# A change to a kernel

A Trainium2 kernel in raw Bass. Each change is traced through the code before it is run; then its result is given, and at the end why.

## The inputs

The reference program's inputs, by name, type and shape:

~~~text
L0_attn_x: float32 [16, 1024, 256]
L0_attn_W_qkv: float32 [256, 768]
L0_attn_b_qkv: float32 [768]
L0_attn_W_proj: float32 [256, 256]
L0_attn_b_proj: float32 [256]
L0_ffn_W_r: float32 [256, 256]
L0_ffn_W_k: float32 [256, 256]
L0_ffn_W_v: float32 [256, 256]
L0_ffn_mu_r: float32 [256]
L0_ffn_mu_k: float32 [256]
~~~

## The kernel

This version passes the check below.

~~~python
from contextlib import ExitStack
import numpy as np
import concourse.bass as bass
import concourse.mybir as mybir
F32 = mybir.dt.float32
BF16 = mybir.dt.bfloat16
ALU = mybir.AluOpType
ACT = mybir.ActivationFunctionType
P = 128
B, T, C = 16, 1024, 256
H, HS = 16, 16
EPS = 1e-5
CC = C // P
TT = T // P
CH = 256
CT = CH // P
NCH = T // CH
G = 4
NG = H // G
QC = 512
NQC = T // QC
KQ = QC // P
TERMS_Q = (0, 0, 0, 1, 1, 2)
TERMS_K = (0, 1, 2, 0, 1, 0)
NT = len(TERMS_Q)
KR = NT * HS
NP = 3
VW = HS + 1
VPAD = 32 - VW
NEG = -1e30
SCALE = HS ** -0.5
class Event:
    def __init__(self, sem, value, time=0.0):
        self.sem, self.value, self.time = sem, value, time
class Counter:
    def __init__(self, sem):
        self.sem, self.value, self.time = sem, 0, 0.0
    def bump(self, by, time):
        self.value += by
        self.time = time
        return Event(self, self.value, time)
    def now(self):
        return Event(self, self.value, self.time)
class Queue:
    def __init__(self, fixed, per, hop):
        self.ops, self.reached = [], {}
        self.fixed, self.per, self.hop, self.time = fixed, per, hop, 0.0
    def wait(self, *events):
        for e in events:
            if e is not None:
                self.time = max(self.time, e.time)
                if self.reached.get(e.sem, 0) < e.value:
                    self.reached[e.sem] = e.value
                    self.ops.append(lambda eng, s=e.sem.sem, v=e.value: eng.wait_ge(s, v))
    def do(self, make, after=(), sig=None, by=1, size=512):
        self.wait(*after)
        self.time += self.fixed + self.per * size
        if sig is None:
            self.ops.append(make)
            return None
        self.ops.append(lambda eng, s=sig.sem: make(eng).then_inc(s, by))
        return sig.bump(by, self.time + self.hop)
    def play(self, eng):
        for op in self.ops:
            op(eng)
class Chunk:
    running = None
    def __init__(self, steps):
        self.steps, self.need, self.count, self.over = steps, 0.0, 0, False
    def advance(self):
        outer, Chunk.running = Chunk.running, self
        try:
            event = next(self.steps)
            self.need = event.time if event is not None else 0.0
            self.count += 1
        except StopIteration:
            self.over = True
        Chunk.running = outer
class Work:
    def __init__(self, chunks, lag, start=0, stop=0, steps=0):
        self.chunks, self.lag = [Chunk(c) for c in chunks], lag
        self.start, self.stop, self.steps = start, stop, steps
    @property
    def done(self):
        return sum(c.count for c in self.chunks)
    def candidates(self):
        ahead = None
        for c in self.chunks:
            if ahead is not None and not ahead.over and ahead.count - c.count < self.lag:
                return
            if not c.over:
                yield c
            ahead = c
    def step(self, now=None):
        while True:
            c = min(self.candidates(), key=lambda c: c.need, default=None)
            if c is None or now is not None and c.need > now:
                return False
            c.advance()
            if not c.over:
                return True
    def need(self):
        return min([c.need for c in self.candidates()], default=0.0)
    def finish(self):
        while self.step():
            pass
    def due(self, at):
        return max(0, min(self.steps, -(-self.steps * (at + 1 - self.start) // (self.stop - self.start))))
def macaron(nc, x, w_r, w_k, w_v, mu_r, mu_k, w_qk, b_qk, w_vv, b_v, w_p, b_p, rope_c, rope_s, out, nb=B):
    ctx = ExitStack()
    with ctx:
        def sb(name, shape, dt=F32):
            return ctx.enter_context(nc.sbuf_tensor(name, shape, dt))
        def counter(name):
            return Counter(ctx.enter_context(nc.semaphore(name)))
        NS, NM, ND = 2, 3, 2
        XR = 3
        RS = 3
        x_sb = sb("x_sb", [P, XR, TT, C])
        xt_sb = sb("xt_sb", [P, 2, CT, C])
        xn_sb = sb("xn_sb", [P, 2, CC, CH + 1])
        dif_sb = sb("dif_sb", [P, 2, CC, CH])
        ka_sb = sb("ka_sb", [P, 2, CC, CH])
        st_sb = sb("st_sb", [P, 2, CT, 6])
        mv_sb = sb("mv_sb", [P, 2, CT, 2])
        rs_sb = sb("rs_sb", [P, 2, CT])
        mhalf_sb = sb("mhalf_sb", [P, CT])
        qb_sb = sb("qb_sb", [P, 2, 2, CH])
        sw_sb = sb("sw_sb", [P, 2, 2, CH])
        part_sb = sb("part_sb", [P, NP, 4, T], BF16)
        v_sb = sb("v_sb", [P, 2, TT, H * VW + VPAD])
        qr_sb = sb("qr_sb", [P, RS, G, T], BF16)
        kr_sb = sb("kr_sb", [P, RS, G, T], BF16)
        pt_sb = sb("pt_sb", [P, 2, G, QC])
        yt_sb = sb("yt_sb", [P, 2, QC])
        den_sb = sb("den_sb", [P, 2, G * QC // P])
        rden_sb = sb("rden_sb", [P, QC])
        yn_sb = sb("yn_sb", [P, NG, T])
        mx_sb = sb("mx_sb", [P, 2, 2, G * TT])
        mres_sb = sb("mres_sb", [P, 2, G * TT])
        mp_sb = sb("mp_sb", [P, 2, NP, G * TT], BF16)
        mt_sb = sb("mt_sb", [P, 2, P], BF16)
        wr_sb = sb("wr_sb", [P, CC, C])
        wk_sb = sb("wk_sb", [P, CC, C])
        wv_sb = sb("wv_sb", [P, CC, C])
        wqk_sb = sb("wqk_sb", [P, CC, 2 * C])
        wvv_sb = sb("wvv_sb", [P, CC, C])
        wp_sb = sb("wp_sb", [P, NG, C])
        mur_sb = sb("mur_sb", [P, CC])
        muk_sb = sb("muk_sb", [P, CC])
        bqk_sb = sb("bqk_sb", [P, 4])
        bv_sb = sb("bv_sb", [P, C])
        cos_sb = sb("cos_sb", [P, T])
        sin_sb = sb("sin_sb", [P, T])
        mask_sb = sb("mask_sb", [P, 2, QC], BF16)
        id_sb = sb("id_sb", [P, P])
        idb_sb = sb("idb_sb", [P, P], BF16)
        ps_s = ctx.enter_context(nc.psum_tensor("ps_s", [P, NS, QC], F32))
        ps_m = ctx.enter_context(nc.psum_tensor("ps_m", [P, NM, QC], F32))
        ps_y = ctx.enter_context(nc.psum_tensor("ps_y", [P, QC], F32))
        ps_d = ctx.enter_context(nc.psum_tensor("ps_d", [P, ND, QC], F32))
        consts = counter("consts")
        x_in = [[counter(f"x_in{r}_{c}") for c in range(NCH)] for r in range(XR)]
        x_out = [[counter(f"x_out{r}_{c}") for c in range(NCH)] for r in range(XR)]
        swapped = [counter("swapped_q"), counter("swapped_k")]
        rows_in = [counter(f"rows_in{r}") for r in range(RS)]
        mrows_in = [counter(f"mrows_in{r}") for r in range(RS)]
        den_out = [counter("den_out0"), counter("den_out1")]
        den_in = [counter("den_in0"), counter("den_in1")]
        pe_score = counter("pe_score")
        pe_maxs = counter("pe_maxs")
        pe_pv = counter("pe_pv")
        pe_dense = counter("pe_dense")
        act_exp = counter("act_exp")
        act_dense = counter("act_dense")
        dve_max = counter("dve_max")
        dve_dense = counter("dve_dense")
        pool_mask = counter("pool_mask")
        pool_dense = counter("pool_dense")
        setup = counter("setup")
        setup_dve = counter("setup_dve")
        pe, act, dve, pool = Queue(0.0, 1 / 2400, 0.2), Queue(0.05, 1 / 1200, 0.1), Queue(0.06, 1 / 960, 0.1), Queue(0.15, 1 / 480, 0.1)
        sp = Queue(0.65, 0.0, 1.6)
        def chunked(w):
            return w.rearrange("(c p) n -> p c n", p=P)
        ev_zero = pool.do(lambda e: e.memset(wp_sb[:, :, :], 0.0), sig=setup)
        const_loads = [
            (wr_sb[:, :, :], chunked(w_r)), (wk_sb[:, :, :], chunked(w_k)), (wv_sb[:, :, :], chunked(w_v)),
            (wqk_sb[:, :, :], chunked(w_qk)), (wvv_sb[:, :, :], chunked(w_vv)),
            (mur_sb[:, :], mu_r), (muk_sb[:, :], mu_k), (bqk_sb[:, :], b_qk),
            (bv_sb[:, :], b_v.broadcast_to([P, C])), (cos_sb[:, :], rope_c), (sin_sb[:, :], rope_s),
        ]
        def load_x(b, c):
            r = b % XR
            src = x[b].rearrange("(t p) c -> p t c", p=P)[:, c * CT:(c + 1) * CT, :]
            return sp.do(lambda e: e.dma_start(x_sb[:, r, c * CT:(c + 1) * CT, :], src),
                         after=[x_out[r][c].now()], sig=x_in[r][c], by=16)
        x_ready = {}
        for c in range(NCH):
            x_ready[0, c] = load_x(0, c)
        for dst, src in const_loads:
            sp.do(lambda e, d=dst, s=src: e.dma_start(d, s), sig=consts, by=16)
        sp.wait(ev_zero)
        for g in range(NG):
            for j in range(G):
                h = G * g + j
                sp.do(lambda e, g=g, j=j, h=h: e.dma_start(wp_sb[32 * j:32 * j + HS, g, :], w_p[h * HS:(h + 1) * HS, :]),
                      sig=consts, by=16)
        sp.do(lambda e: e.dma_start(wp_sb[HS:HS + 1, 0, :], b_p), sig=consts, by=16)
        ev_const = consts.now()
        for b in range(1, min(nb, XR)):
            for c in range(NCH):
                x_ready[b, c] = load_x(b, c)
        pool.do(lambda e: e.memset(id_sb[:, :], 0.0), sig=setup)
        pool.do(lambda e: e.memset(idb_sb[:, :], 0.0), sig=setup)
        ev_mz = pool.do(lambda e: e.memset(mask_sb[:, :, :], 0.0), sig=setup)
        pool.wait(ev_mz)
        for t in (id_sb, idb_sb):
            pool.do(lambda e, t=t: e.affine_select(out=t[:, :], in_=t[:, :], compare_op=ALU.not_equal, fill=1.0,
                                                   base=0, pattern=[[-1, P]], channel_multiplier=1), sig=setup)
        pool.do(lambda e: e.affine_select(out=mask_sb[:, 1, QC - P:QC], in_=mask_sb[:, 1, QC - P:QC], compare_op=ALU.is_ge,
                                          fill=NEG, base=0, pattern=[[-1, P]], channel_multiplier=1), sig=setup)
        dve.do(lambda e: e.memset(rden_sb[:, :], 1.0), sig=setup_dve)
        ev_ones = dve.do(lambda e: e.memset(kr_sb[KR:KR + NP, :, :, :], 1.0), sig=setup_dve)
        pool.do(lambda e: e.memset(mhalf_sb[:, :], -0.5), sig=setup)
        ev_setup = pool.do(lambda e: e.memset(v_sb[:, :, :, :], 1.0), sig=setup)
        ev_wv = dve.do(lambda e: e.tensor_scalar(wv_sb[:, :, :], wv_sb[:, :, :], 0.25, None, ALU.mult),
                       after=[ev_const], sig=setup_dve)
        for q in (pe, act, dve, pool):
            q.wait(ev_const, ev_setup, ev_ones)
        pe.wait(ev_wv)
        sp.wait(ev_ones)
        count = {"score": 0, "maxs": 0, "tick": 0, "y": 0, "dense": 0}
        done = {}
        def last(*step):
            return done.get(step)
        def layernorm(b, c, s):
            r = b % XR
            for t in range(CT):
                ev = dve.do(lambda e, t=t: e.bn_stats(st_sb[:, s, t, :], x_sb[:, r, c * CT + t, :]),
                            after=[x_ready[b, c]], sig=dve_dense, size=256)
            for t in range(CT):
                ev_mv = dve.do(lambda e, t=t: e.bn_aggr(mv_sb[:, s, t, :], st_sb[:, s, t, :]),
                               after=[ev, last("rstd", s)], sig=dve_dense, size=16)
            yield ev_mv
            ev = pool.do(lambda e: e.tensor_scalar(rs_sb[:, s, :], mv_sb[:, s, :, 1], EPS, None, ALU.add),
                         after=[ev_mv, last("normed", s)], sig=pool_dense, size=16)
            done["rstd", s] = ev
            ev = pool.do(lambda e: e.tensor_tensor(rs_sb[:, s, :], rs_sb[:, s, :], mhalf_sb[:, :], ALU.pow),
                         after=[ev], sig=pool_dense, size=240)
            yield ev
            for t in range(CT):
                ev_xt = dve.do(lambda e, t=t: e.tensor_scalar(
                    xt_sb[:, s, t, :], x_sb[:, r, c * CT + t, :], mv_sb[:, s, t, 0:1], rs_sb[:, s, t:t + 1],
                    ALU.subtract, ALU.mult), after=[ev, last("transposed", s), last("x_added", s)], sig=dve_dense, size=256)
            done["normed", s] = ev_xt
            yield ev_xt
            return ev_xt
        READ_SLACK = 0.25
        held = {}
        def next_bank():
            count["dense"] += 1
            if count["dense"] % ND in held and len(held) < ND:
                count["dense"] += 1
            d = count["dense"] % ND
            if d in held:
                held[d].advance()
                assert d not in held
            return d
        def hold(d, ev):
            held[d] = Chunk.running
            return ev
        def read_ready():
            for chunk in list(held.values()):
                if chunk.need <= pe.time + READ_SLACK:
                    chunk.advance()
        def read(d, ev):
            done["dense_out", d] = ev
            held.pop(d, None)
        def transposed(s, ev_xt, ev_carry=None):
            d = next_bank()
            pe.wait(ev_xt, last("dense_out", d))
            for cc in range(CC):
                for t in range(CT):
                    final = (cc, t) == (CC - 1, CT - 1)
                    ev = pe.do(lambda e, d=d, cc=cc, t=t: e.transpose(
                        ps_d[:, d, cc * CH + t * P:cc * CH + (t + 1) * P], xt_sb[:, s, t, cc * P:(cc + 1) * P],
                        id_sb[:, :]), sig=pe_dense if final else None, size=P)
            done["transposed", s] = ev
            yield hold(d, ev)
            e2 = act.do(lambda e, d=d: e.activation(xn_sb[:, s, :, 1:CH + 1],
                                               by_half(ps_d[:, d, :]), ACT.Copy),
                        after=[ev, ev_carry, last("mixed", s), last("carried", s), last("v_made", s)],
                        sig=act_dense)
            read(d, e2)
            return e2
        def product(parts, after):
            d = next_bank()
            pe.wait(*after, last("dense_out", d))
            for n, (cols, pairs) in enumerate(parts):
                for k, (l, r) in enumerate(pairs):
                    final = n == len(parts) - 1 and k == len(pairs) - 1
                    ev = pe.do(lambda e, d=d, cols=cols, l=l, r=r, k=k, m=len(pairs): e.matmul(
                        ps_d[:, d, cols], l, r, start=(k == 0), stop=(k == m - 1)), sig=pe_dense if final else None, size=4 * CH)
            return ev, d
        def halves(n):
            return slice(n * CH, (n + 1) * CH)
        def by_half(ap):
            return ap.rearrange("p (t n) -> p t n", t=CT)
        v_ready, parts_ready, y_ready, projected = {}, {}, {}, {}
        last_xn = {}
        def ffn_chunk(b, c, s, finish=None):
            r = b % XR
            ev_xt = yield from layernorm(b, c, s)
            if c == 0:
                ev_carry = pool.do(lambda e: e.memset(xn_sb[:, s, :, 0:1], 0.0), after=[last("mixed", s)], sig=pool_dense)
            else:
                sp_, ev_prev = last_xn[b]
                ev_carry = pool.do(lambda e: e.tensor_copy(xn_sb[:, s, :, 0:1], xn_sb[:, sp_, :, CH:CH + 1]),
                                   after=[ev_prev, last("mixed", s)], sig=pool_dense)
                done["carried", sp_] = ev_carry
            ev_xn = yield from transposed(s, ev_xt, ev_carry)
            last_xn[b] = (s, ev_xn)
            yield ev_xn
            cur, prev = xn_sb[:, s, :, 1:CH + 1], xn_sb[:, s, :, 0:CH]
            ev_d = pool.do(lambda e: e.tensor_tensor(dif_sb[:, s, :, :], cur, prev, ALU.subtract),
                           after=[ev_xn, ev_carry, last("r_made", s)], sig=pool_dense)
            yield ev_d
            for cc in range(CC):
                ev_xk = dve.do(lambda e, cc=cc: e.scalar_tensor_tensor(
                    out=ka_sb[:, s, cc, :], in0=dif_sb[:, s, cc, :], scalar=muk_sb[:, cc:cc + 1],
                    in1=xn_sb[:, s, cc, 0:CH], op0=ALU.mult, op1=ALU.add), after=[ev_d, last("kv_made", s)], sig=dve_dense, size=320)
            for cc in range(CC):
                ev_xr = dve.do(lambda e, cc=cc: e.scalar_tensor_tensor(
                    out=dif_sb[:, s, cc, :], in0=dif_sb[:, s, cc, :], scalar=mur_sb[:, cc:cc + 1],
                    in1=xn_sb[:, s, cc, 0:CH], op0=ALU.mult, op1=ALU.add), after=[ev_xk], sig=dve_dense, size=320)
            done["mixed", s] = ev_xr
            yield ev_xk
            ev, d = product([(halves(m), [(wk_sb[:, cc, m * P:(m + 1) * P], ka_sb[:, s, cc, :]) for cc in range(CC)])
                          for m in range(CC)], [ev_xk])
            yield hold(d, ev)
            ev_relu = act.do(lambda e, d=d: e.activation(ka_sb[:, s, :, :], by_half(ps_d[:, d, :]), ACT.Relu),
                             after=[ev, last("kv_made", s)], sig=act_dense)
            read(d, ev_relu)
            yield ev_relu
            ev_ka = act.do(lambda e: e.activation(ka_sb[:, s, :, :], ka_sb[:, s, :, :], ACT.Square),
                           after=[ev_relu], sig=act_dense)
            ev, d = product([(halves(t), [(dif_sb[:, s, cc, t * P:(t + 1) * P], wr_sb[:, cc, :]) for cc in range(CC)])
                          for t in range(CT)], [ev_xr])
            done["r_made", s] = ev
            yield hold(d, ev)
            ev_th = act.do(lambda e, d=d: e.activation(xt_sb[:, s, :, :], by_half(ps_d[:, d, :]), ACT.Tanh, scale=0.5),
                           after=[ev, last("transposed", s)], sig=act_dense)
            read(d, ev_th)
            yield ev_ka
            ev, d = product([(halves(t), [(ka_sb[:, s, cc, t * P:(t + 1) * P], wv_sb[:, cc, :]) for cc in range(CC)])
                          for t in range(CT)], [ev_ka])
            done["kv_made", s] = ev
            yield hold(d, ev)
            ev_u = dve.do(lambda e, d=d: e.scalar_tensor_tensor(
                out=xt_sb[:, s, :, :], in0=xt_sb[:, s, :, :], scalar=1.0, in1=by_half(ps_d[:, d, :]),
                op0=ALU.add, op1=ALU.mult), after=[ev, ev_th], sig=dve_dense)
            read(d, ev_u)
            yield ev_u
            xc = x_sb[:, r, c * CT:(c + 1) * CT, :]
            x_ready[b, c] = pool.do(lambda e: e.tensor_tensor(xc, xc, xt_sb[:, s, :, :], ALU.add),
                                    after=[ev_u, x_ready[b, c]], sig=pool_dense)
            done["x_added", s] = x_ready[b, c]
            if finish is not None:
                finish(b, c)
            yield
        FFN_STEPS = 14
        def qkv_chunk(b, c, s):
            ev_xt = yield from layernorm(b, c, s)
            ev_xn = yield from transposed(s, ev_xt)
            yield ev_xn
            biased, turned = [], []
            for n in range(2):
                ev, d = product([(halves(m), [(wqk_sb[:, cc, (2 * n + m) * P:(2 * n + m + 1) * P],
                                            xn_sb[:, s, cc, 1:CH + 1]) for cc in range(CC)]) for m in range(2)], [ev_xn])
                yield hold(d, ev)
                for m in range(2):
                    eb = act.do(lambda e, d=d, m=m, n=n: e.activation(
                        qb_sb[:, n, m, :], ps_d[:, d, halves(m)], ACT.Identity, bias=bqk_sb[:, 2 * n + m:2 * n + m + 1]),
                        after=[ev, last("low_made", n)], sig=act_dense, size=256)
                read(d, eb)
                sp.wait(eb, last("turned", n))
                for q in range(4):
                    es = sp.do(lambda e, n=n, q=q: e.dma_start(
                        sw_sb[32 * q:32 * q + 32, n, :, :], qb_sb[32 * (q ^ 1):32 * (q ^ 1) + 32, n, :, :]),
                        sig=swapped[n], by=16)
                biased.append(eb)
                turned.append(es)
                yield
            ev, d = product([(halves(t), [(xn_sb[:, s, cc, 1 + t * P:1 + (t + 1) * P], wvv_sb[:, cc, :])
                                       for cc in range(CC)]) for t in range(CT)], [ev_xn])
            done["v_made", s] = ev
            yield hold(d, ev)
            for t in range(CT):
                dst = v_sb[:, b % 2, c * CT + t, 0:H * VW].rearrange("p (h w) -> p h w", w=VW)[:, :, 0:HS]
                v_ready[b] = dve.do(lambda e, d=d, t=t, dst=dst: e.tensor_tensor(
                    dst, ps_d[:, d, halves(t)].rearrange("p (h d) -> p h d", d=HS),
                    bv_sb[:, :].rearrange("p (h d) -> p h d", d=HS), ALU.add),
                    after=[ev, last("pv", b % 2)], sig=dve_dense, size=256)
            read(d, v_ready[b])
            yield turned[0]
            cols = slice(c * CH, (c + 1) * CH)
            cos = cos_sb[:, cols].rearrange("p (o n) -> p o n", o=1).broadcast_to([P, 2, CH])
            sin = sin_sb[:, cols].rearrange("p (o n) -> p o n", o=1).broadcast_to([P, 2, CH])
            q = [qb_sb[:, n, :, :] for n in range(2)]
            w = [sw_sb[:, n, :, :] for n in range(2)]
            part = [[part_sb[:, i, 2 * n:2 * n + 2, cols] for i in range(NP)] for n in range(2)]
            ev1, ev2, ev3, ev4, ev5, ev6 = [{} for _ in range(6)]
            newest = [None]
            def turn(n):
                ev1[n] = pool.do(lambda e: e.tensor_tensor(q[n], q[n], cos, ALU.mult), after=[biased[n], turned[n]],
                                 sig=pool_dense)
                ev2[n] = dve.do(lambda e: e.tensor_tensor(w[n], w[n], sin, ALU.mult), after=[turned[n]], sig=dve_dense)
                newest[0] = ev1[n]
            def add(n):
                ev3[n] = dve.do(lambda e: e.tensor_tensor(q[n], q[n], w[n], ALU.add), after=[ev1[n], ev2[n]],
                                sig=dve_dense)
                done["turned", n] = newest[0] = ev3[n]
            def high(n):
                ev4[n] = act.do(lambda e: e.activation(part[n][0], q[n], ACT.Copy),
                                after=[ev3[n], last("all_gathered")], sig=act_dense)
                newest[0] = ev4[n]
            def rest(n):
                ev5[n] = pool.do(lambda e: e.tensor_tensor(q[n], q[n], part[n][0], ALU.subtract), after=[ev4[n]],
                                 sig=pool_dense)
                newest[0] = ev5[n]
            def middle(n):
                ev6[n] = act.do(lambda e: e.activation(part[n][1], q[n], ACT.Copy), after=[ev5[n]], sig=act_dense)
                newest[0] = ev6[n]
            def low(n):
                ev = pool.do(lambda e: e.tensor_tensor(part[n][2], q[n], part[n][1], ALU.subtract),
                             after=[ev6[n], last("all_gathered")], sig=pool_dense)
                done["low_made", n] = ev
                parts_ready[b] = parts_ready.get(b, []) + [ev4[n], ev6[n], ev]
            todo = [turn, add, high, rest, middle, low]
            for step in range(len(todo) + 1):
                if step < len(todo):
                    todo[step](0)
                if step > 0:
                    todo[step - 1](1)
                yield newest[0]
        QKV_STEPS = 18
        FFN_LAG, QKV_LAG = 7, 14
        def proj_chunk(b, c):
            r = b % XR
            ev, d = product([(halves(t), [(yn_sb[:, g, (c * CT + t) * P:(c * CT + t + 1) * P], wp_sb[:, g, :])
                                       for g in range(NG)]) for t in range(CT)], y_ready[b])
            done["projected",] = ev
            projected[b] = projected.get(b, 0) + 1
            yield hold(d, ev)
            xc = x_sb[:, r, c * CT:(c + 1) * CT, :]
            x_ready[b, c] = dve.do(lambda e, d=d: e.tensor_tensor(xc, xc, by_half(ps_d[:, d, :]), ALU.add),
                                   after=[ev, x_ready[b, c]], sig=dve_dense)
            read(d, x_ready[b, c])
            yield
        def store(b, c):
            r = b % XR
            dst = out[b].rearrange("(t p) c -> p t c", p=P)[:, c * CT:(c + 1) * CT, :]
            sp.do(lambda e: e.dma_start(dst, x_sb[:, r, c * CT:(c + 1) * CT, :]), after=[x_ready[b, c]],
                  sig=x_out[r][c], by=16)
            if b + XR < nb:
                x_ready[b + XR, c] = load_x(b + XR, c)
        def first_ffn(b, alone=False, **when):
            chunks = [ffn_chunk(b, c, c % 2 if alone else 0) for c in range(NCH)]
            return Work(chunks, FFN_LAG if alone else FFN_STEPS, steps=NCH * FFN_STEPS, **when)
        def qkv(b, alone=False, **when):
            return Work([qkv_chunk(b, c, c % 2 if alone else 0) for c in range(NCH)], QKV_LAG, steps=NCH * QKV_STEPS, **when)
        def second_ffn(b, alone=False, **when):
            chunks = [ffn_chunk(b, c, c % 2 if alone else 1, store) for c in range(NCH)]
            return Work(chunks, FFN_LAG if alone else FFN_STEPS, steps=NCH * FFN_STEPS, **when)
        def projection(b, **when):
            return Work([proj_chunk(b, c) for c in range(NCH)], 1, steps=2 * NCH, **when)
        rows_ready, mrows_ready = {}, {}
        def gather_rows(n):
            b, g = divmod(n, NG)
            slot, m, base = n % RS, g // 2, 64 * (g % 2)
            assert len(parts_ready[b]) == 6 * NCH
            sp.wait(*parts_ready[b], last("scores", slot))
            for dst, tile, terms in ((kr_sb, 2 + m, TERMS_K), (qr_sb, m, TERMS_Q)):
                for t, part in enumerate(terms):
                    ev = sp.do(lambda e, dst=dst, tile=tile, t=t, part=part: e.dma_start(
                        dst[t * HS:(t + 1) * HS, slot, :, :], part_sb[base:base + 64, part, tile, :]),
                        sig=rows_in[slot], by=16)
                    if t % 2:
                        yield
            rows_ready[n] = ev
            if g == NG - 1:
                done["all_gathered",] = ev
        MAX_ORDER = [i for k in range(TT // 2) for i in (TT - 1 - k, k)]
        def max_units(n):
            slot, two = n % RS, n % 2
            for i in MAX_ORDER:
                for j in range(G):
                    for piece in range(i // KQ + 1):
                        u = count["maxs"] % NM
                        count["maxs"] += 1
                        k0 = piece * QC
                        width = min(QC, (i + 1) * P - k0)
                        pe.wait(rows_ready[n], last("max_taken", u))
                        ev = pe.do(lambda e, u=u, i=i, j=j, k0=k0, width=width: e.matmul(
                            ps_m[:, u, 0:width], qr_sb[0:KR, slot, j, i * P:(i + 1) * P],
                            kr_sb[0:KR, slot, j, k0:k0 + width], start=True, stop=True), sig=pe_maxs, size=width)
                        m0 = QC - width if k0 + width == (i + 1) * P else 0
                        done["max_taken", u] = dve.do(lambda e, u=u, i=i, j=j, piece=piece, width=width, m0=m0, diag=(k0 + width == (i + 1) * P): e.tensor_tensor_reduce(
                            ps_m[:, u, 0:width], ps_m[:, u, 0:width],
                            mask_sb[:, 1, m0:QC] if diag else mask_sb[:, 0, 0:width], 1.0, -3e38,
                            ALU.add, ALU.max, mx_sb[:, two, piece, j * TT + i:j * TT + i + 1]),
                            after=[ev, last("max_parts", two)], sig=dve_max, size=width)
                        yield last("max_taken", count["maxs"] % NM)
            late = [mx_sb[:, two, piece, :].rearrange("p (j i) -> p j i", i=TT)[:, :, KQ:TT] for piece in range(2)]
            e1 = dve.do(lambda e: e.tensor_tensor(late[0], late[0], late[1], ALU.max), after=[dve_max.now()], sig=dve_max)
            hi, mid, lo = (mp_sb[:, two, i, :] for i in range(NP))
            e1 = dve.do(lambda e: e.tensor_scalar(hi, mx_sb[:, two, 0, :], -1.0, None, ALU.mult),
                        after=[e1, last("max_transposed", two)], sig=dve_max)
            e1 = dve.do(lambda e: e.scalar_tensor_tensor(out=mres_sb[:, two, :], in0=mx_sb[:, two, 0, :], scalar=-1.0,
                                                         in1=hi, op0=ALU.mult, op1=ALU.subtract), after=[e1], sig=dve_max)
            done["max_parts", two] = e1
            e1 = dve.do(lambda e: e.tensor_copy(mid, mres_sb[:, two, :]), after=[e1], sig=dve_max)
            ev_mp = dve.do(lambda e: e.tensor_tensor(lo, mres_sb[:, two, :], mid, ALU.subtract), after=[e1], sig=dve_max,
                           size=320)
            yield ev_mp
            nrow = NP * G * TT
            d = next_bank()
            mt_ps = ps_d[:, d, 0:P // 2].bitcast(BF16)
            ev = pe.do(lambda e: e.transpose(mt_ps[0:nrow, :], mp_sb[:, two, :, :].rearrange("p i n -> p (i n)"),
                                             idb_sb[:, :]), after=[ev_mp, last("dense_out", d)], sig=pe_dense)
            done["max_transposed", two] = ev
            e2 = act.do(lambda e: e.activation(mt_sb[0:nrow, two, :], mt_ps[0:nrow, :], ACT.Copy),
                        after=[ev, last("max_rows", two)], sig=act_dense)
            done["dense_out", d] = e2
            mrows_ready[n] = sp.do(lambda e: e.dma_start(
                qr_sb[KR:KR + NP, slot, :, :].rearrange("o j (i q) -> o (j i) q", q=P), mt_sb[0:nrow, two, :]),
                after=[e2], sig=mrows_in[slot], by=16)
            done["max_rows", two] = mrows_ready[n]
            yield
        MAX_STEPS = G * sum(i // KQ + 1 for i in range(TT)) + 2
        def normalise(b, g, qc, ev_pv):
            k = count["y"] % 2
            count["y"] += 1
            e1 = act.do(lambda e: e.activation(yt_sb[:, k, :], ps_y[:, :], ACT.Copy),
                        after=[ev_pv, last("normalised", k)], sig=act_dense)
            done["y_out",] = e1
            spread = sp.do(lambda e: e.dma_start(den_sb[:, k, :], yt_sb[HS:HS + 32 * (G - 1) + 1:32, k, :]),
                           after=[e1, last("gathered_back", k)], sig=den_out[k], by=16)
            def later():
                yield spread
                e2 = dve.do(lambda e: e.reciprocal(den_sb[:, k, :], den_sb[:, k, :]), after=[spread], sig=dve_dense, size=100)
                back = sp.do(lambda e: e.dma_start(rden_sb[0:32 * (G - 1) + 1:32, :], den_sb[:, k, :]),
                             after=[e2, last("normalised_any")], sig=den_in[k], by=16)
                done["gathered_back", k] = back
                yield back
                e3 = dve.do(lambda e: e.stream_shuffle(rden_sb[:, :], rden_sb[:, :], [0] * 32), after=[back],
                            sig=dve_dense)
                yield e3
                assert g or qc or not b or projected[b - 1] == NCH
                e4 = pool.do(lambda e: e.tensor_tensor(yn_sb[:, g, qc * QC:(qc + 1) * QC], yt_sb[:, k, :],
                                                       rden_sb[:, :], ALU.mult), after=[e3, last("projected")],
                             sig=pool_dense)
                done["normalised", k] = done["normalised_any",] = e4
                y_ready[b] = [e4]
            return Work([later()], 1)
        def pv(tick):
            b, g, qc, kb, width, buf, ready = tick
            last_kb = KQ * (qc + 1) - 1
            pe.wait(ready, v_ready[b])
            if kb == 0:
                pe.wait(last("y_out"))
            for j in range(G):
                col = (G * g + j) * VW
                ev = pe.do(lambda e, j=j, col=col: e.matmul(
                    ps_y[32 * j:32 * j + 32, QC - width:QC], v_sb[:, b % 2, kb, col:col + 32],
                    pt_sb[:, buf, j, 0:width], start=(kb == 0), stop=(kb == last_kb)),
                    sig=pe_pv if j == G - 1 else None, size=width)
            done["pt_read", buf] = done["pv", b % 2] = ev
            if kb == last_kb:
                return normalise(b, g, qc, ev)
            return None
        def attention_tick(n, qc, kb, before, fill):
            b, g = divmod(n, NG)
            slot = n % RS
            buf = count["tick"] % 2
            count["tick"] += 1
            skip = max(0, kb - KQ * qc) * P
            width = QC - skip
            q0 = qc * QC + skip
            later = None
            for j in range(G):
                u = count["score"] % NS
                count["score"] += 1
                ev = pe.do(lambda e, j=j, u=u: e.matmul(
                    ps_s[:, u, 0:width], kr_sb[0:KR + NP, slot, j, kb * P:(kb + 1) * P],
                    qr_sb[0:KR + NP, slot, j, q0:q0 + width], start=True, stop=True),
                    after=[rows_ready[n], mrows_ready[n], last("exp", u)], sig=pe_score, size=width)
                e2 = act.do(lambda e, j=j, u=u: e.activation(pt_sb[:, buf, j, 0:width], ps_s[:, u, 0:width],
                                                             ACT.Exp, scale=SCALE),
                            after=[ev, last("pt_read", buf)], sig=act_exp, size=width)
                done["exp", u] = e2
                fill(j, last("exp", (u + 1) % NS))
                if before is not None and (j == PV_LAST or j >= PV_AT and before[-1].time <= pe.time + PV_SLACK):
                    if j == PV_LAST:
                        fill(j, before[-1])
                    later = pv(before)
                    before = None
            done["scores", slot] = ev
            ready = e2
            if kb >= KQ * qc:
                diag = pt_sb[:, buf, :, 0:P]
                ready = pool.do(lambda e: e.affine_select(out=diag, in_=diag, compare_op=ALU.is_ge, fill=0.0, base=0,
                                                          pattern=[[0, G], [1, P]], channel_multiplier=-1),
                                after=[e2], sig=pool_mask)
            return (b, g, qc, kb, width, buf, ready), later
        first_ffn(0, alone=True).finish()
        qkv(0, alone=True).finish()
        for n in range(2):
            Work([gather_rows(n)], 1).finish()
        Work([max_units(0)], 1).finish()
        n_groups = nb * NG
        ticks = [(qc, kb) for qc in range(NQC) for kb in range(KQ * (qc + 1))]
        NTK = len(ticks)
        PV_AT, PV_LAST = 2, 3
        PV_SLACK = 0.0
        GATHER_AT = [6, 1, 9, 6]
        PROJ_START, PROJ_STOP = 3, KQ + 1
        QKV_START, QKV_STOP = 14, 33
        assert NTK + GATHER_AT[1] < QKV_START and QKV_STOP <= 2 * NTK + GATHER_AT[2]
        SLACK, EARLY = 0.0, 16
        LATE_MAX, LATE = 10, 10
        before, later, gather = None, None, None
        for b in range(nb):
            streams = []
            if b > 0:
                streams.append(projection(b - 1, start=PROJ_START * G, stop=PROJ_STOP * G))
                streams.append(second_ffn(b - 1, start=7 * G, stop=(NG * NTK - 2) * G))
            if b + 1 < nb:
                streams.append(first_ffn(b + 1, start=0, stop=(QKV_START - 1) * G))
                streams.append(qkv(b + 1, start=QKV_START * G, stop=QKV_STOP * G))
            for g in range(NG):
                n = b * NG + g
                maxima = Work([max_units(n + 1)], 1, 0, (NTK - 2) * G, MAX_STEPS) if n + 1 < n_groups else None
                for k, (qc, kb) in enumerate(ticks):
                    at = (g * NTK + k) * G
                    if at == PROJ_STOP * G and b > 0:
                        if later is not None:
                            later.finish()
                        streams[0].finish()
                    if at == QKV_START * G and b + 1 < nb:
                        gather.finish()
                        streams[-2].finish()
                    if at == QKV_STOP * G and b + 1 < nb:
                        streams[-1].finish()
                    if k == GATHER_AT[g] and n + 2 < n_groups:
                        gather = Work([gather_rows(n + 2)], 1)
                    def fill(p, bank, at=at, k=k):
                        if later is not None:
                            later.step(pe.time)
                        if gather is not None:
                            gather.step()
                        now = [(maxima, k * G + p)] if maxima is not None else []
                        now += [(st, at + p) for st in streams if st.start <= at + p]
                        read_ready()
                        for st, x in now:
                            while st.done < st.due(x):
                                late = LATE_MAX if st is maxima else LATE
                                if not st.step(pe.time) and not (st.due(x) - st.done > late and st.step()):
                                    break
                                read_ready()
                        while bank is not None and pe.time < bank.time:
                            ahead = [(st.need(), i, st) for i, (st, x) in enumerate(now) if st.done < st.due(x + EARLY)]
                            if not ahead or min(ahead)[0] > bank.time - SLACK or not min(ahead)[2].step():
                                break
                            read_ready()
                    if at == PROJ_START * G and b > 0 and later is not None:
                        later.finish()
                    before, nl = attention_tick(n, qc, kb, before, fill)
                    if nl is not None:
                        if later is not None:
                            later.finish()
                        later = nl
                if maxima is not None:
                    maxima.finish()
            for st in streams:
                st.finish()
        later.finish()
        pv(before).finish()
        projection(nb - 1).finish()
        second_ffn(nb - 1, alone=True).finish()
        for r in range(XR):
            for c in range(NCH):
                sp.wait(x_out[r][c].now())
        block = ctx.enter_context(nc.Block())
        @block.tensor
        def _(eng):
            pe.play(eng)
        @block.scalar
        def _(eng):
            act.play(eng)
        @block.vector
        def _(eng):
            dve.play(eng)
        @block.gpsimd
        def _(eng):
            pool.play(eng)
        @block.sync
        def _(eng):
            sp.play(eng)
def rope_tables():
    pos = np.arange(T, dtype=np.float32)[:, None]
    i = np.arange(1, HS // 2 + 1, dtype=np.float32)[None]
    theta = (np.float32(1.0) / np.float32(10000.0) ** (np.float32(2.0) * (i - np.float32(1.0)) / np.float32(HS))).astype(np.float32)
    ang = (pos * theta).astype(np.float32)
    cos, sin = np.cos(ang).T, np.sin(ang).T
    signed = np.stack([-sin, sin])
    cos = np.broadcast_to(cos[None, None, :, None, :], (2, 2, HS // 2, G, T))
    signed = np.broadcast_to(signed[None, :, :, None, :], (2, 2, HS // 2, G, T))
    return (np.ascontiguousarray(cos.reshape(P, T), dtype=np.float32),
            np.ascontiguousarray(signed.reshape(P, T), dtype=np.float32))
def kernel(L0_attn_x, L0_attn_W_qkv, L0_attn_b_qkv, L0_attn_W_proj, L0_attn_b_proj, L0_ffn_W_r, L0_ffn_W_k,
           L0_ffn_W_v, L0_ffn_mu_r, L0_ffn_mu_k):
    import concourse.bacc as bacc
    from concourse.bass_utils import run_bass_kernel_spmd
    x = np.ascontiguousarray(L0_attn_x)
    w = np.asarray(L0_attn_W_qkv).reshape(C, 2, 2, G, 3, HS // 2, 2)
    bq = np.asarray(L0_attn_b_qkv).reshape(2, 2, G, 3, HS // 2, 2)
    w_qk = w[:, :, :, :, 0:2].transpose(0, 4, 1, 2, 6, 5, 3).reshape(C, 2 * C)
    b_qk = bq[:, :, :, 0:2].transpose(3, 0, 1, 5, 4, 2).reshape(4, P).T
    w_v = np.asarray(L0_attn_W_qkv).reshape(C, H, 3, HS)[:, :, 2].reshape(C, C)
    b_v = np.asarray(L0_attn_b_qkv).reshape(H, 3, HS)[:, 2].reshape(1, C)
    rope_c, rope_s = rope_tables()
    arrays = {
        "x": x,
        "w_r": np.asarray(L0_ffn_W_r).T, "w_k": np.asarray(L0_ffn_W_k).T, "w_v": np.asarray(L0_ffn_W_v).T,
        "mu_r": np.asarray(L0_ffn_mu_r).reshape(CC, P).T, "mu_k": np.asarray(L0_ffn_mu_k).reshape(CC, P).T,
        "w_qk": w_qk, "b_qk": b_qk, "w_vv": w_v, "b_v": b_v,
        "w_p": np.asarray(L0_attn_W_proj), "b_p": np.asarray(L0_attn_b_proj).reshape(1, C),
        "rope_c": rope_c, "rope_s": rope_s,
    }
    arrays = {n: np.ascontiguousarray(a) for n, a in arrays.items()}
    nc = bacc.Bacc("TRN2", target_bir_lowering=False, num_devices=1)
    aps = {n: nc.dram_tensor(n, a.shape, mybir.dt.from_np(a.dtype), kind="ExternalInput").ap() for n, a in arrays.items()}
    out = nc.dram_tensor("out", x.shape, mybir.dt.from_np(x.dtype), kind="ExternalOutput").ap()
    macaron(nc, out=out, nb=x.shape[0], **aps)
    r = run_bass_kernel_spmd(nc, [arrays], core_ids=[0])
    return r.results[0]["out"]
~~~

## The check

Each version is built for the chip and then run in the instruction-level simulator with its race detector on. The run must end, and the outputs must be finite and agree with the reference within bounds. A version can fail by a data race, a semaphore race, a deadlock, NaN or inf, wrong values, a read of memory that it has not written, or a refusal by the build. The simulator fills memory that was never written with NaN and refuses most reads of bytes that still belong to an earlier tile.

## Change 1, to the kernel above

~~~diff
--- before.py
+++ after.py
@@ -120,6 +120,7 @@
         xt_sb = sb("xt_sb", [P, 2, CT, C])
         xn_sb = sb("xn_sb", [P, 2, CC, CH + 1])
         dif_sb = sb("dif_sb", [P, 2, CC, CH])
+        carry_sb = sb("carry_sb", [P, 2, CC, 1])
         ka_sb = sb("ka_sb", [P, 2, CC, CH])
         st_sb = sb("st_sb", [P, 2, CT, 6])
         mv_sb = sb("mv_sb", [P, 2, CT, 2])
@@ -159,6 +160,7 @@
         ps_m = ctx.enter_context(nc.psum_tensor("ps_m", [P, NM, QC], F32))
         ps_y = ctx.enter_context(nc.psum_tensor("ps_y", [P, QC], F32))
         ps_d = ctx.enter_context(nc.psum_tensor("ps_d", [P, ND, QC], F32))
+        consts_ffn = counter("consts_ffn")
         consts = counter("consts")
         x_in = [[counter(f"x_in{r}_{c}") for c in range(NCH)] for r in range(XR)]
         x_out = [[counter(f"x_out{r}_{c}") for c in range(NCH)] for r in range(XR)]
@@ -184,10 +186,13 @@
         def chunked(w):
             return w.rearrange("(c p) n -> p c n", p=P)
         ev_zero = pool.do(lambda e: e.memset(wp_sb[:, :, :], 0.0), sig=setup)
+        ffn_loads = [
+            (wr_sb[:, :, :], chunked(w_r)), (wk_sb[:, :, :], chunked(w_k)), (wv_sb[:, :, :], chunked(w_v)),
+            (mur_sb[:, :], mu_r), (muk_sb[:, :], mu_k),
+        ]
         const_loads = [
-            (wr_sb[:, :, :], chunked(w_r)), (wk_sb[:, :, :], chunked(w_k)), (wv_sb[:, :, :], chunked(w_v)),
             (wqk_sb[:, :, :], chunked(w_qk)), (wvv_sb[:, :, :], chunked(w_vv)),
-            (mur_sb[:, :], mu_r), (muk_sb[:, :], mu_k), (bqk_sb[:, :], b_qk),
+            (bqk_sb[:, :], b_qk),
             (bv_sb[:, :], b_v.broadcast_to([P, C])), (cos_sb[:, :], rope_c), (sin_sb[:, :], rope_s),
         ]
         def load_x(b, c):
@@ -198,6 +203,10 @@
         x_ready = {}
         for c in range(NCH):
             x_ready[0, c] = load_x(0, c)
+            if c == 0:
+                for dst, src in ffn_loads:
+                    sp.do(lambda e, d=dst, s=src: e.dma_start(d, s), sig=consts_ffn, by=16)
+        ev_ffn = consts_ffn.now()
         for dst, src in const_loads:
             sp.do(lambda e, d=dst, s=src: e.dma_start(d, s), sig=consts, by=16)
         sp.wait(ev_zero)
@@ -221,15 +230,15 @@
         pool.do(lambda e: e.affine_select(out=mask_sb[:, 1, QC - P:QC], in_=mask_sb[:, 1, QC - P:QC], compare_op=ALU.is_ge,
                                           fill=NEG, base=0, pattern=[[-1, P]], channel_multiplier=1), sig=setup)
         dve.do(lambda e: e.memset(rden_sb[:, :], 1.0), sig=setup_dve)
-        ev_ones = dve.do(lambda e: e.memset(kr_sb[KR:KR + NP, :, :, :], 1.0), sig=setup_dve)
         pool.do(lambda e: e.memset(mhalf_sb[:, :], -0.5), sig=setup)
-        ev_setup = pool.do(lambda e: e.memset(v_sb[:, :, :, :], 1.0), sig=setup)
+        heads = v_sb[:, :, :, 0:H * VW].rearrange("p b t (h w) -> p (b t) h w", w=VW)
+        pool.do(lambda e: e.memset(heads[:, :, :, HS:VW], 1.0), sig=setup)
+        ev_setup = pool.do(lambda e: e.memset(v_sb[:, :, :, H * VW:], 1.0), sig=setup)
         ev_wv = dve.do(lambda e: e.tensor_scalar(wv_sb[:, :, :], wv_sb[:, :, :], 0.25, None, ALU.mult),
-                       after=[ev_const], sig=setup_dve)
+                       after=[ev_ffn], sig=setup_dve)
         for q in (pe, act, dve, pool):
-            q.wait(ev_const, ev_setup, ev_ones)
+            q.wait(ev_ffn, ev_setup)
         pe.wait(ev_wv)
-        sp.wait(ev_ones)
         count = {"score": 0, "maxs": 0, "tick": 0, "y": 0, "dense": 0}
         done = {}
         def last(*step):
@@ -290,7 +299,7 @@
             yield hold(d, ev)
             e2 = act.do(lambda e, d=d: e.activation(xn_sb[:, s, :, 1:CH + 1],
                                                by_half(ps_d[:, d, :]), ACT.Copy),
-                        after=[ev, ev_carry, last("mixed", s), last("carried", s), last("v_made", s)],
+                        after=[ev, ev_carry, last("mixed", s), last("v_made", s)],
                         sig=act_dense)
             read(d, e2)
             return e2
@@ -308,23 +317,24 @@
         def by_half(ap):
             return ap.rearrange("p (t n) -> p t n", t=CT)
         v_ready, parts_ready, y_ready, projected = {}, {}, {}, {}
-        last_xn = {}
         def ffn_chunk(b, c, s, finish=None):
             r = b % XR
             ev_xt = yield from layernorm(b, c, s)
+            first = slice(0, 1)
+            k = 0 if finish is None else 1
             if c == 0:
-                ev_carry = pool.do(lambda e: e.memset(xn_sb[:, s, :, 0:1], 0.0), after=[last("mixed", s)], sig=pool_dense)
+                ev_carry = pool.do(lambda e: e.memset(xn_sb[:, s, :, first], 0.0), after=[last("mixed", s)], sig=pool_dense)
             else:
-                sp_, ev_prev = last_xn[b]
-                ev_carry = pool.do(lambda e: e.tensor_copy(xn_sb[:, s, :, 0:1], xn_sb[:, sp_, :, CH:CH + 1]),
-                                   after=[ev_prev, last("mixed", s)], sig=pool_dense)
-                done["carried", sp_] = ev_carry
+                ev_carry = pool.do(lambda e: e.tensor_copy(xn_sb[:, s, :, first], carry_sb[:, k, :, :]),
+                                   after=[last("carry_saved", k), last("mixed", s)], sig=pool_dense)
             ev_xn = yield from transposed(s, ev_xt, ev_carry)
-            last_xn[b] = (s, ev_xn)
             yield ev_xn
+            done["carry_saved", k] = ev_saved = pool.do(
+                lambda e: e.tensor_copy(carry_sb[:, k, :, :], xn_sb[:, s, :, CH:CH + 1]),
+                after=[ev_xn, ev_carry], sig=pool_dense)
             cur, prev = xn_sb[:, s, :, 1:CH + 1], xn_sb[:, s, :, 0:CH]
             ev_d = pool.do(lambda e: e.tensor_tensor(dif_sb[:, s, :, :], cur, prev, ALU.subtract),
-                           after=[ev_xn, ev_carry, last("r_made", s)], sig=pool_dense)
+                           after=[ev_xn, ev_saved, last("r_made", s)], sig=pool_dense)
             yield ev_d
             for cc in range(CC):
                 ev_xk = dve.do(lambda e, cc=cc: e.scalar_tensor_tensor(
@@ -445,7 +455,7 @@
                     todo[step - 1](1)
                 yield newest[0]
         QKV_STEPS = 18
-        FFN_LAG, QKV_LAG = 7, 14
+        FFN_LAG = FFN_STEPS // 2
         def proj_chunk(b, c):
             r = b % XR
             ev, d = product([(halves(t), [(yn_sb[:, g, (c * CT + t) * P:(c * CT + t + 1) * P], wp_sb[:, g, :])
@@ -465,17 +475,24 @@
                   sig=x_out[r][c], by=16)
             if b + XR < nb:
                 x_ready[b + XR, c] = load_x(b + XR, c)
-        def first_ffn(b, alone=False, **when):
-            chunks = [ffn_chunk(b, c, c % 2 if alone else 0) for c in range(NCH)]
-            return Work(chunks, FFN_LAG if alone else FFN_STEPS, steps=NCH * FFN_STEPS, **when)
-        def qkv(b, alone=False, **when):
-            return Work([qkv_chunk(b, c, c % 2 if alone else 0) for c in range(NCH)], QKV_LAG, steps=NCH * QKV_STEPS, **when)
+        def first_ffn(b, **when):
+            return Work([ffn_chunk(b, c, 0) for c in range(NCH)], FFN_STEPS, steps=NCH * FFN_STEPS, **when)
+        def qkv(b, **when):
+            return Work([qkv_chunk(b, c, 0) for c in range(NCH)], QKV_STEPS, steps=NCH * QKV_STEPS, **when)
+        def first_chunks(b):
+            def both(c):
+                yield from ffn_chunk(b, c, c % 2)
+                if c == 0:
+                    for q in (pe, act, dve, pool):
+                        q.wait(ev_const)
+                yield from qkv_chunk(b, c, c % 2)
+            return Work([both(c) for c in range(NCH)], (FFN_STEPS + QKV_STEPS) // 2)
         def second_ffn(b, alone=False, **when):
             chunks = [ffn_chunk(b, c, c % 2 if alone else 1, store) for c in range(NCH)]
             return Work(chunks, FFN_LAG if alone else FFN_STEPS, steps=NCH * FFN_STEPS, **when)
         def projection(b, **when):
             return Work([proj_chunk(b, c) for c in range(NCH)], 1, steps=2 * NCH, **when)
-        rows_ready, mrows_ready = {}, {}
+        rows_ready, mrows_ready, ev_ones = {}, {}, {}
         def gather_rows(n):
             b, g = divmod(n, NG)
             slot, m, base = n % RS, g // 2, 64 * (g % 2)
@@ -595,7 +612,7 @@
                 ev = pe.do(lambda e, j=j, u=u: e.matmul(
                     ps_s[:, u, 0:width], kr_sb[0:KR + NP, slot, j, kb * P:(kb + 1) * P],
                     qr_sb[0:KR + NP, slot, j, q0:q0 + width], start=True, stop=True),
-                    after=[rows_ready[n], mrows_ready[n], last("exp", u)], sig=pe_score, size=width)
+                    after=[rows_ready[n], mrows_ready[n], ev_ones[slot], last("exp", u)], sig=pe_score, size=width)
                 e2 = act.do(lambda e, j=j, u=u: e.activation(pt_sb[:, buf, j, 0:width], ps_s[:, u, 0:width],
                                                              ACT.Exp, scale=SCALE),
                             after=[ev, last("pt_read", buf)], sig=act_exp, size=width)
@@ -614,8 +631,11 @@
                                                           pattern=[[0, G], [1, P]], channel_multiplier=-1),
                                 after=[e2], sig=pool_mask)
             return (b, g, qc, kb, width, buf, ready), later
-        first_ffn(0, alone=True).finish()
-        qkv(0, alone=True).finish()
+        first_chunks(0).finish()
+        pool.wait(pool_dense.now())
+        for slot in range(RS):
+            ev_ones[slot] = pool.do(lambda e, slot=slot: e.memset(kr_sb[KR:KR + NP, slot, :, :], 1.0), sig=setup)
+            pool.wait(ev_ones[slot])
         for n in range(2):
             Work([gather_rows(n)], 1).finish()
         Work([max_units(0)], 1).finish()
~~~

### Trace

**Step 1. Hunks in order.**
- Adds `carry_sb` `[P, 2, CC, 1]`, 16 bytes per partition.
- Adds semaphore `consts_ffn`; splits five weight loads into `ffn_loads`, issued after `load_x(0, 0)`.
- Removes the DVE memset of `kr_sb[KR:KR + NP]` and its event; memsets only parts of `v_sb`; the start-up wait becomes `ev_ffn, ev_setup`; `sp.wait(ev_ones)` goes.
- `transposed` loses `last("carried", s)`.
- `ffn_chunk` carries the last column through `carry_sb[:, k]`.
- `QKV_LAG` goes; `first_ffn` and `qkv` use slot 0 with full lags; `first_chunks` is added with a wait on `ev_const`.
- `ev_ones` becomes a dict; the score matmul waits on `ev_ones[slot]`; Pool memsets `kr_sb` rows 96 to 98 per slot.

**Step 2. Space.** In bytes: `x_sb` 24576, `xt`/`dif`/`ka`/`qb`/`sw`/`yt` 6 x 4096 = 24576, `xn` 4112, `part`/`qr`/`kr` 73728, `v_sb` 2 x 8 x 287 x 4 = 18368, `pt` 16384, `yn` 16384. Running sum: 178128. `rden` 2048, weights 2048 x 4 + 4096 x 2 = 16384, `cos`/`sin` 8192, `mask` 2048, `bv` 1024, `id`s 768 bring 208592. The maxima buffers add 1664, and the small ones 96+32+16+8+128+32 = 312: 210568. With `carry_sb` 210584. The Trainium skill (SBUF) gives about 208 KiB usable, 212992. About 2.3 KiB remains, more than small roundings take.

**Step 3. Constant loads.** `consts_ffn` gets 5 x 16 = 80, and `ev_ffn` is 80, the full total, so no partial DMA count can meet it. `consts` gets 6 + 16 + 1 = 23 DMAs, 368, and `ev_const` is taken after all of them. Does an FFN instruction read something left in `consts`? It reads `wr`, `wk`, `wv`, `mur`, `muk` (all in `ffn_loads`), `id_sb` and `mhalf_sb` (under `ev_setup`). The scaling of `wv_sb` waits on `ev_ffn`, and `pe.wait(ev_wv)` stays. Closed.

**Step 4. Who waits for the remaining constants?** `wqk`, `wvv` on PE, `bqk` on ACT, `bv`, `cos`, `sin` on DVE and Pool are read first in `qkv_chunk`. `both(0)` puts `q.wait(ev_const)` on all four queues before its own `qkv_chunk`. Could chunk 1 queue a qkv instruction earlier? The lag is 16, so chunk 1 reaches count 14 only after chunk 0 has passed about 30. Chunk 0 crosses into qkv at 14. A forced `held[d].advance()` moves only one step past a hold. Closed.

**Step 5. Yields.** FFN: layernorm 3, transpose hold 4, `ev_xn` 5, `ev_d` 6, `ev_xk` 7, hold 8, relu 9, hold 10, `ev_ka` 11, hold 12, `ev_u` 13, end 14. QKV: 5, then 2 per `n` to 9, hold 10, `turned` 11, then 7 to 18. The total is 32. Chunk 2, sharing slot 0 with chunk 0, starts when chunk 1 has 16, so chunk 0 has at least 31; the missing piece is only `low(1)`, which touches `qb_sb` and `part_sb`.
`qb_sb` has no slot: can chunk 1 overwrite it before chunk 0's `low`? Chunk 1 writes it after its qkv hold 6, count 20. Above 17 it needs chunk 0 `over`, since 32 - 17 < 16. By then `last("low_made", n)` is chunk 0's. Closed, and `len(parts_ready[0])` is 6 x 4 as the assert wants.

**Step 6. Bank holding.** Can `held[d].advance()` re-enter a running generator? Each hold is followed, on resume, by a `read(d, ...)` and a yield before any further `product`, in `both` as well since it only delegates. The running chunk holds nothing when it calls `next_bank`. The assert holds.

**Step 7. The carry, first trips.** Chunk 0, slot 0: Pool memsets column 0; ACT writes columns 1 to 256 after `ev_carry`; Pool saves column 256 after `[ev_xn, ev_carry]`. Chunk 1, slot 1: its copy waits on `last("carry_saved", 0)`. It is queued on advance 4, needing chunk 0 at 19 or more; the save was queued on chunk 0's advance 6. In the alone second FFN, lag 7, it needs 10, still above 6. In the streams the lag is 14. So the name is always set for `c > 0`.
May chunk 1's save overwrite the carry before its own copy has read it? The save waits on `ev_carry`, that very copy. At a new batch, `ev_carry` is a later value of `pool_dense` than the old save, so the wait covers that too. The two FFNs that run together use `k` 0 and 1. Closed.

**Step 8. Removed `carried` wait.** The reader of `xn_sb[:, s, :, CH:CH + 1]` is now the save. The next ACT write of slot `s` waits on `mixed`, which is `ev_xr` after `ev_xk` after `ev_d`, and `ev_d` has `ev_saved` in its list. The qkv transpose in the same slot uses the same `mixed`, queued on advance 7 of the FFN, so the raw carry is already saved before qkv overwrites it. The next column-0 write waits on `mixed` as well. For slot reuse by chunk 2, `v_made` of chunk 0 (count 24) is present. Closed.

**Step 9. `v_sb`.** `heads` merges `b` (stride 2296) and `t` (stride 287, count 8), and 8 x 287 = 2296, so one dim serves: `[P, 16, 16, 1]`. The memsets cover column 16 of each head and columns 272 to 286. PV reads `col:col + 32`; head 0 reads 0 to 31, head 15 reads 255 to 286. Are columns 0 to 15 of every head written? DVE writes them for each `c * CT + t`, 0 to 7, and `pv` waits on `v_ready[b]`, the last of these. Buffer 1 is filled by qkv of batch 1 before its first use. No NaN gets in.

**Step 10. `rden_sb`.** Its DVE memset was covered by the old `ev_ones`. Now `setup_dve` is 1 for it and 2 for `ev_wv`; only PE waits on 2. Is the SP write into `rden_sb` ordered? SP waits on `e1` of ACT (through `spread`'s issue) , ACT on `ev_pv`, and PE passed `setup_dve >= 2`, reachable only with both increments. DVE's shuffle waits on `back`, which follows. Closed by `pe.wait(ev_wv)`.

**Step 11. Ones rows.** `KR` is 96, and the Pool memset covers partitions 96 to 98 in SBUF, legal for Pool. Gathers write 0 to 95; the maxima matmuls read `0:KR`. The score matmul reads 0 to 98 and waits on `ev_ones[slot]`, set for slots 0, 1, 2. Can an increment of `setup` meet an older wait? Pool itself waits on `ev_setup` before continuing, and after each memset waits on its event, so the values come in order. No later write touches those `kr_sb` rows.

**Step 12. Deadlock and names.** Every event is made by an instruction already queued when it is waited on, so no cycle can form. `QKV_LAG` and `alone` for `first_ffn` and `qkv` have no remaining users. Lambdas capture `k`, `s`, `first`, which are not reassigned; `slot` is bound by default. A qkv lag of 18 is stricter than 14, and `finish()` still completes the stream before its rows are gathered.

**Step 13. Weighing.** No fault survived. The riskiest access is the qkv transpose overwriting `xn_sb` column 256 after `carried` was dropped; `after=[ev_xn, ev_saved, ...]` on `ev_d`, reached through `mixed`, orders it. Next is the `rden_sb` memset, ordered through PE. The forecast is a pass.

Verdict before the run: it passes the check (chance of passing: 90 in 100).

### Result

The version passed the check.

## Why change 1 passed

A near version failed with a data race:

~~~text
RaceCondition: Serialization hazard (Pool instruction with Q7 core 6 writing SBUF partitions 96-111 then Pool instruction with Q7 core 0 writing SBUF partitions 96-111): the earlier instruction is Pool instruction #71 and engine Pool is only synchronized with Pool instructions through #69 when the current instruction issues; two Q7 cores both reading, or both writing, the same 16 SBUF partitions at the same time can corrupt data and hang the Pool engine (seen on trn2 hardware). Make the Pool engine wait for the earlier instruction's completion before it issues the current one.
Earlier instruction:
[cut]
~~~

From that version to this one:

~~~diff
--- before.py
+++ after.py
@@ -633,6 +633,8 @@
             return (b, g, qc, kb, width, buf, ready), later
         first_chunks(0).finish()
+        pool.wait(pool_dense.now())
         for slot in range(RS):
             ev_ones[slot] = pool.do(lambda e, slot=slot: e.memset(kr_sb[KR:KR + NP, slot, :, :], 1.0), sig=setup)
+            pool.wait(ev_ones[slot])
         for n in range(2):
             Work([gather_rows(n)], 1).finish()
~~~

The riskiest place is the new Pool memset of `kr_sb[KR:KR + NP, slot, :, :]`, which starts at partition 96. The message supplies the rule: Pool's Q7 cores are counted from the operand's start partition, so core 0 writes 96 to 98 here, while core 6 writes 96 to 111 in a full-height Pool instruction. Two cores must not both write the same 16 partitions unless Pool has waited for the earlier completion. The Trainium skill (GPSIMD) says that consecutive Pool instructions are no barrier between cores.

The near version lacks both added waits. Its message names #71, core 6, then core 0, with Pool synchronized only through #69. Likely #71 is the last chunk's `low(1)`: it waits on `middle(1)`, which waits on `rest(1)`, while `low(0)` and `low(1)` have no wait behind them. `pool.wait(pool_dense.now())` closes that pair. `pool.wait(ev_ones[slot])` closes the reverse one, core 0 before a later full-height Pool write; that line removed alone is not run.

In the original kernel DVE did this memset, so there was no Pool pair. The other printed Pool operands start at partition 0.

On a chip. No chip run of this version is shown, and a pass in the simulator leaves that open.

The trace in hindsight. The recounted numbers stand: 210584 bytes, 368 on `consts`, 32 yields per combined chunk. The real risk was missed, though. Step 11 took the partition-96 memset as "legal for Pool" and used `pool.wait(ev_ones[slot])` only to order `setup` values; it never asked which Q7 core writes partitions 96 to 98. No step quotes `pool.wait(pool_dense.now())`, the line that orders the memset behind the last `low` instructions. Step 13 therefore ranked the `xn_sb` overwrite as riskiest. The pass settles, for the simulator, the doubts about the carry, `rden_sb`, the partial `v_sb` memset and the space total.

To carry over. When an instruction moved to Pool starts at a partition other than 0, count its Q7 cores from that start and check for a completion wait or an explicit drain against the Pool instructions before and after it in which another core also reads, or also writes, the same 16 partitions.
